# A change to a kernel

A Trainium2 kernel in raw Bass. Each change is traced through the code before it is run; then its result is given, and at the end why.

## The inputs

From the reference program:

~~~python
kernel_name = 'mk_perceiver_d2_seqx_r2_c17fb3'
~~~

The reference program's inputs, by name, type and shape:

~~~text
x: float32 [16, 64, 512]
ctx_1024: float32 [16, 512, 512]
mask_Bx1x1xS2_fk0: float32 [16, 1, 1, 512]
L0_xattn_Wq: float32 [512, 512]
L0_xattn_bq: float32 [512]
L0_xattn_Wk: float32 [512, 512]
L0_xattn_bk: float32 [512]
L0_xattn_Wv: float32 [512, 512]
L0_xattn_bv: float32 [512]
L0_xattn_Wo: float32 [512, 512]
L0_xattn_bo: float32 [512]
L0_attn_key: float32 [4, 512, 512]
L0_attn_value: float32 [4, 512, 512]
L0_attn_time_maa_x: float32 [512]
L0_attn_time_maa_w: float32 [512]
L0_attn_time_maa_k: float32 [512]
L0_attn_time_maa_v: float32 [512]
L0_attn_time_maa_r: float32 [512]
L0_attn_time_maa_w1: float32 [512, 128]
L0_attn_time_maa_w2: float32 [4, 32, 512]
L0_attn_time_decay: float32 [512]
L0_attn_time_decay_w1: float32 [512, 64]
L0_attn_time_decay_w2: float32 [64, 512]
L0_attn_time_faaaa: float32 [8, 64]
L0_attn_W_r: float32 [512, 512]
L0_attn_W_k: float32 [512, 512]
L0_attn_W_v: float32 [512, 512]
L0_attn_W_o: float32 [512, 512]
L0_attn_ln_w: float32 [512]
L0_attn_ln_b: float32 [512]
L0_ffn_w_gate: float32 [1408, 512]
L0_ffn_w_up: float32 [1408, 512]
L0_ffn_w_down: float32 [512, 1408]
L1_attn_q_Wv: float32 [8, 64, 64]
L1_attn_q_Wr: float32 [7, 64, 64]
L1_attn_q_Wl: float32 [7, 64, 64]
L1_attn_q_b: float32 [512]
L1_attn_k_Wv: float32 [8, 64, 64]
L1_attn_k_Wr: float32 [7, 64, 64]
L1_attn_k_Wl: float32 [7, 64, 64]
L1_attn_k_b: float32 [512]
L1_attn_v_Wv: float32 [8, 64, 64]
L1_attn_v_Wr: float32 [7, 64, 64]
L1_attn_v_Wl: float32 [7, 64, 64]
L1_attn_v_b: float32 [512]
L1_attn_o_Wv: float32 [8, 64, 64]
L1_attn_o_Wr: float32 [7, 64, 64]
L1_attn_o_Wl: float32 [7, 64, 64]
L1_attn_o_b: float32 [512]
L1_ffn_w_gate: float32 [2048, 512]
L1_ffn_w_up: float32 [2048, 512]
L1_ffn_w_down: float32 [512, 2048]
~~~

## The kernel

This version passes the check below. Parts that the changes do not touch are left out, as marked.

~~~python
import numpy as np
import concourse.bass as bass
from concourse import mybir
F32 = mybir.dt.float32
BF16 = mybir.dt.bfloat16
I32 = mybir.dt.int32
F32R = mybir.dt.float32r
ALU = mybir.AluOpType
ACT = mybir.ActivationFunctionType
AX = mybir.AxisListType
P = 128
B, T, D = 16, 64, 512
# ... lines 13 to 234 left out
def projected_attention(nc, g, d, w):
# ... lines 236 to 256 left out
        before = n_head // 2 if first else it * (n_body // 2) + (n_head + n_first - n_body) // 2
# ... lines 258 to 274 left out
    with nc.Block() as block:
# ... lines 276 to 347 left out
        def _(pe):
# ... lines 349 to 367 left out
            def scores(par, s):
                for e in range(2):
                    for i in range(2):
                        half, r = s // 2, 2 * (s % 2) + i
                        rows = slice(32 * r, 32 * r + 32)
                        last = nc.tensor.matmul(score[i][e * T:(e + 1) * T, :], w.QS[par][rows, 2 * half + e, :],
                                                w.KT[par][rows, 2 * half + e, :], start=True, stop=True)
                last.then_inc(score_full, 1)
# ... lines 376 to 407 left out
            scores(0, 0)
            def body(it, first, last):
# ... lines 410 to 429 left out
                for u in range(2):
                    for s in range(DOUBLES):
                        u1, s1 = following(u, s)
                        n = b0 * PAIRS + (u * PAIRS + 2 * s)
                        if not (last and u1 == 2):
# ... lines 435 to 438 left out
                            scores(u1 % 2, s1)
# ... lines 440 to 538 left out
        def _(dve):
# ... lines 540 to 573 left out
            def add_out(it, u, s, bank, before):
                t, cols = it + (u // 2 - 1), slice((s - 2) * 256, (s - 1) * 256)
                dve.wait_ge(work_full[bank], before + 1)
                nc.vector.tensor_tensor(g.X[:, t, cols], g.X[:, t, cols], work[bank][:, 0:256], ALU.add).then_inc(x_done, 1)
# ... lines 578 to 618 left out
            def body(it, first, last):
                b0 = it * 2
                uses = bank_uses(first, last)
                for u in range(2):
                    for s in range(DOUBLES):
# ... lines 624 to 640 left out
                        if ("out", u, s) in uses:
                            if s == 2:
                                dve.wait_ge(bias_added, it + u // 2)
                            add_out(it, u, s, *work_bank(it, first, last, ("out", u, s)))
                if last:
                    finish_heads(B - 1, 1)
                    dve.wait_ge(bias_added, TILES)
                    add_out(it, 2, 2, *work_bank(it, first, last, ("out", 2, 2)))
                    add_out(it, 2, 3, *work_bank(it, first, last, ("out", 2, 3)))
# ... lines 650 to 661 left out
def cross_attention(nc, g, d, w):
# ... lines 663 to 677 left out
    with nc.Block() as block:
# ... lines 679 to 719 left out
        def _(pe):
# ... lines 721 to 732 left out
            def scores(k):
                b, s = k // DOUBLES, k % DOUBLES
                half = s // 2
                pe.wait_ge(key_ready, b * CH + 2 * half + 2)
                for e in range(2):
                    c = 2 * half + e
                    for i in range(2):
                        rows = slice(32 * (2 * (s % 2) + i), 32 * (2 * (s % 2) + i) + 32)
                        last = nc.tensor.matmul(score[2 * (k % 2) + i][e * T:(e + 1) * T, :], w.QT[rows, c, b * T:(b + 1) * T],
                                                w.KT[b % 2][rows, c, :], start=True, stop=True)
                last.then_inc(score_full, 1)
# ... lines 744 to 777 left out
            for k in range(2):
                scores(k)
            pe.wait_ge(key_ready, CH)
            for k in range(STEPS):
# ... lines 782 to 785 left out
                if k + 2 < STEPS:
                    scores(k + 2)
# ... lines 788 to 796 left out
        def _(act):
# ... lines 798 to 805 left out
            def heads_copy(b):
                act.wait_ge(half_full, 2 * b + 2)
                nc.scalar.activation(w.headsT[b % 2][:, :], pv[:, 0:256], ACT.Copy).then_inc(heads_out, 1)
# ... lines 809 to 812 left out
            for k in range(STEPS):
# ... lines 814 to 825 left out
                if s == 0 and b > 0:
                    heads_copy(b - 1)
            heads_copy(B - 1)
# ... lines 829 to 1311 left out
    w.weights_loaded, w.zeroed = g.sems.take("sp_weights_loaded"), g.sems.take("sp_zeroed")
    def zeros(pool):
        nc.gpsimd.memset(w.band[0:64, :, :, 192:256], 0.0).then_inc(w.zeroed, 1)
        nc.gpsimd.memset(w.band[64:P, :, :, 0:64], 0.0).then_inc(w.zeroed, 1)
    def loads(sp):
        sp.dma_start(w.sparse[:, :], d.sparse).then_inc(w.weights_loaded, 16)
        for i, name in enumerate("qkvo"):
            for half, win, c0, c1, src, b0 in band_blocks(name, d):
                sp.dma_start(w.band[half * 64:(half + 1) * 64, i, c0:c1, win * 64:(win + 1) * 64],
                             src[b0:b0 + 2 * (c1 - c0) - 1:2].rearrange("c s t -> s c t")).then_inc(w.weights_loaded, 16)
    return loads, zeros
BANK_ORDER = [0, 4, 1, 5, 2, 6, 3, 7]
def sparse_projections(nc, g, w):
    s = lambda n: g.sems.take(f"sp_{n}")
    full, taken, bias_added = s("full"), s("taken"), s("bias_added")
    tokens = lambda j: slice(j // CH * 512, (j // CH + 1) * 512)
    with nc.Block() as block:
        @block.gpsimd
        def _(pool):
            for t in range(TILES):
                nc.gpsimd.tensor_tensor(g.X[:, t, :], g.X[:, t, :], g.rows[:, 3, :], ALU.add).then_inc(bias_added, 1)
        @block.tensor
        def _(pe):
            def from_below(i, j):
                c = j % CH
                return nc.tensor.matmul(g.bank[j][0:64, :], w.band[64:P, i, c - 1, 192:256], g.XNT[64:P, c - 1, tokens(j)],
                                        start=False, stop=True, skip_group_check=True)
            def from_above(i, j):
                c = j % CH
                return nc.tensor.matmul(g.bank[j][64:P, :], w.band[0:64, i, c + 1, 0:64], g.XNT[0:64, c + 1, tokens(j)],
                                        start=False, stop=True, skip_group_check=True)
            pe.wait_ge(w.weights_loaded, 16 * (1 + 4 * 6))
            pe.wait_ge(w.zeroed, 2)
            for i in range(2):
                for n, j in enumerate(BANK_ORDER):
                    if i > 0:
                        pe.wait_ge(taken, n + 1)
                    nc.tensor.matmul(g.bank[j][:, :], w.band[:, i, j % CH, 64:192], g.XNT[:, j % CH, tokens(j)],
                                     start=True, stop=True, skip_group_check=True)
                for k in range(8):
                    last = None
                    if (k + 4) % CH < CH - 1:
                        last = from_above(i, (k + 4) % 8)
                    if k % CH > 0:
                        last = from_below(i, k)
                    if k >= CH:
                        last.then_inc(full, 1)
            for n, j in enumerate(BANK_ORDER):
                pe.wait_ge(taken, 8 + n + 1)
                for c in range(CH):
                    for i, (kc, win, cols) in enumerate(band_terms(c)):
                        last = nc.tensor.matmul(g.bank[j][:, c * P + cols.start:c * P + cols.stop],
                                                g.XNT[:, kc, n * P:(n + 1) * P], w.band[:, 2, kc, win],
                                                start=i == 0, stop=True, skip_group_check=i > 0)
                last.then_inc(full, 1)
        @block.vector
        def _(dve):
            for i, to in enumerate((w.QT, w.kT)):
                for n, j in enumerate(BANK_ORDER):
                    dve.wait_ge(full, CH * i + n // 2 + 1)
                    nc.vector.tensor_scalar(to[:, j % CH, tokens(j)], g.bank[j][:, :], g.columns[:, j % CH, 11 + i:12 + i],
                                            SCALE if i == 0 else 1.0, ALU.add, ALU.mult).then_inc(taken, 1)
            for t, j in enumerate(BANK_ORDER):
                dve.wait_ge(full, 2 * CH + t + 1)
                for e in range(2):
                    rows = slice(e * T, (e + 1) * T)
                    for half in range(2):
                        cols = slice(half * 256, (half + 1) * 256)
                        ins = nc.vector.tensor_tensor(w.VB[half * T:(half + 1) * T, 2 * t + e, :], g.bank[j][rows, cols],
                                                      g.rows[rows, 2, cols], ALU.add)
                ins.then_inc(taken, 1)
GROUPS = B // 4
UNITS = GROUPS * 4
def sparse_attention(nc, g, w):
    s = lambda n: g.sems.take(f"sa_{n}")
    score_full, masked, max_done, shifted, exp_done = s("score_full"), s("masked"), s("max_done"), s("shifted"), s("exp_done")
    sum_done, rinv_done, scaled = s("sum_done"), s("rinv_done"), s("scaled")
    probt_full, probt_ready, heads_full, heads_ready = s("probt_full"), s("probt_ready"), s("heads_full"), s("heads_ready")
    out_full, x_done = s("out_full"), s("x_done")
    score, probt, pv, out = g.bank[0:4], g.bank[4], g.bank[5:7], g.bank[7]
# ... lines 1392 to 1398 stand in the diff
            def subtract_max(v):
                pool.wait_ge(max_done, v + 1)
                nc.gpsimd.tensor_tensor(blocks(prob(v)[:, :]), blocks(prob(v)[:, :]), spread(w.rowmax[v % 4][:, :]),
                                        ALU.subtract).then_inc(shifted, 1)
            def scale(v):
                pool.wait_ge(rinv_done, v + 1)
                nc.gpsimd.tensor_tensor(blocks(prob(v)[:, :]), blocks(prob(v)[:, :]), spread(w.rinv[v % 4][:, :]),
                                        ALU.mult).then_inc(scaled, 1)
            for v in range(UNITS + 2):
                if v < UNITS:
                    subtract_max(v)
                if v >= 2:
                    scale(v - 2)
        @block.tensor
        def _(pe):
            def scores(group):
                pe.wait_ge(masked, 4 * group)
                for half in range(2):
                    for b in range(4):
                        at, tok = b * P + half * T, slice((4 * group + b) * T, (4 * group + b + 1) * T)
                        for e in range(2):
                            for r in range(4):
                                rows = slice(32 * r, 32 * r + 32)
                                last = nc.tensor.matmul(score[r][e * T:(e + 1) * T, at:at + T], w.QT[rows, 2 * half + e, tok],
                                                        w.kT[rows, 2 * half + e, tok], start=True, stop=True)
                last.then_inc(score_full, 1)
            def turn(v):
                pe.wait_ge(scaled, v + 1)
                if v > 0:
                    pe.wait_ge(probt_ready, v)
                for b in range(4):
                    last = nc.tensor.transpose(probt[:, b * P:(b + 1) * P], prob(v)[:, b * P:(b + 1) * P], g.ident[:, :])
                last.then_inc(probt_full, 1)
            def products(v):
                group, r = v // 4, v % 4
                pe.wait_ge(probt_ready, v + 1)
                if r == 0 and group > 0:
                    pe.wait_ge(heads_ready, 2 * group)
                for e in range(2):
                    for b in range(4):
                        for half in range(2):
                            rows = slice(half * T, (half + 1) * T)
                            last = nc.tensor.matmul(pv[half][32 * r:32 * r + 32, (4 * e + b) * T:(4 * e + b + 1) * T],
                                                    w.VB[rows, 4 * group + b, e * P + 32 * r:e * P + 32 * r + 32],
                                                    w.PT[v % 2][rows, b * P + e * T:b * P + (e + 1) * T], start=True, stop=True)
                last.then_inc(heads_full, 1)
            def out_product(t):
                group = t // 2
                pe.wait_ge(heads_ready, 2 * group + 2)
                if t > 0:
                    pe.wait_ge(x_done, t)
                tok = slice(t % 2 * P, (t % 2 + 1) * P)
                for c in range(CH):
                    for i, (kc, win, cols) in enumerate(band_terms(c)):
                        last = nc.tensor.matmul(out[:, c * P + cols.start:c * P + cols.stop], w.headsT[group % 2][:, kc, tok],
                                                w.band[:, 3, kc, win], start=i == 0, stop=True, skip_group_check=i > 0)
# ... lines 1455 to 1468 stand in the diff
                act.wait_ge(heads_full, 4 * group + 4)
                for half in range(2):
                    nc.scalar.activation(w.headsT[group % 2][:, 2 * half:2 * half + 2, :].rearrange("p c n -> p (c n)"),
                                         pv[half][:, :], ACT.Copy).then_inc(heads_ready, 1)
            for v in range(UNITS + STEPS_MORE):
# ... lines 1474 to 1484 stand in the diff
                dve.wait_ge(out_full, t + 1)
                nc.vector.tensor_tensor(g.X[:, t, :], g.X[:, t, :], out[:, :], ALU.add).then_inc(x_done, 1)
            for v in range(UNITS + STEPS_MORE):
                if v < UNITS:
                    dve.wait_ge(score_full, v // 4 + 1)
                    if v >= len(w.prob):
                        dve.wait_ge(probt_full, v - len(w.prob) + 1)
                    nc.vector.tensor_tensor(blocks(prob(v)[:, :]), blocks(score[v % 4][:, :]),
                                            w.sparse[:, :].unsqueeze(1).to_broadcast([P, PAIRS, T]), ALU.add).then_inc(masked, 1)
                    dve.wait_ge(masked, v + 1)
                    nc.vector.tensor_reduce(w.rowmax[v % 4][:, :], blocks(prob(v)[:, :]), AX.X, ALU.max).then_inc(max_done, 1)
                if 2 <= v < UNITS + 2:
                    dve.wait_ge(exp_done, v - 1)
# ... lines 1498 to 1505 stand in the diff
    ones_done, total_full, mean_done = g.sems.take("ones_done"), g.sems.take("total_full"), g.sems.take("mean_done")
    with nc.Block() as block:
        @block.gpsimd
        def _(pool):
            nc.gpsimd.memset(ones, 1.0).then_inc(ones_done, 1)
        @block.tensor
        def _(pe):
            pe.wait_ge(ones_done, 1)
            nc.tensor.matmul(g.bank[0][:, 0:3], ones, g.abs_sum[:, 0:3], start=True, stop=True).then_inc(total_full, 1)
        @block.vector
        def _(dve):
            dve.wait_ge(total_full, 1)
            nc.vector.tensor_scalar(g.mean[:, 0:3], g.bank[0][:, 0:3], 1.0 / (INTER1 * D), 1e-5, ALU.mult,
                                    ALU.max).then_inc(mean_done, 1)
            dve.wait_ge(mean_done, 1)
            nc.vector.reciprocal(g.inv_mean[:, 0:3], g.mean[:, 0:3]).then_inc(mean_done, 1)
def ternary_loads(g, d, w):
    loaded = [g.sems.take(f"tern_loaded{i}") for i in range(3)]
    def loads(sp):
        for i in range(3):
            n = INTER1 if i == 2 else D
            flat = d.ternary[i].rearrange("p n -> (p n)").rearrange("(r n) -> r n", n=n)
            sp.dma_start(w.raw[i][:, :].rearrange("p (r n) -> p r n", n=n),
                         flat.rearrange("(r p) n -> p r n", p=P)).then_inc(loaded[i], 16)
    return loads, loaded
def ternary_weights(nc, g, w, loaded):
    turned = g.sems.take("tern_turned")
    copied = [g.sems.take(f"tern_copied{i}") for i in range(2)]
    PIECES, PIECE = 8, 1024
    def copy(k):
        i, j = k // PIECES, k % PIECES
        src = g.bank[k % 8][:, :].bitcast(BF16)
        if i < 2:
            return ((w.gateT, w.upT)[i][:, :, 2 * j * P:(2 * j + 2) * P].rearrange("p c (r n) -> p r c n", n=P),
                    src.rearrange("p (r c n) -> p r c n", c=CH, n=P))
        return w.downT[:, j % 2 * 8:(j % 2 + 1) * 8, j // 2 * P:(j // 2 + 1) * P], src.rearrange("p (c n) -> p c n", n=P)
    with nc.Block() as block:
        @block.tensor
        def _(pe):
            for k in range(3 * PIECES):
                i, j = k // PIECES, k % PIECES
                if j == 0:
                    pe.wait_ge(loaded[i], 16)
                if k >= 8:
                    pe.wait_ge(copied[k % 2], (k - 8) // 2 + 1)
                bank = g.bank[k % 8][:, :].bitcast(BF16)
                for c in range(PIECE // P):
                    at = j * PIECE + c * P
                    last = nc.tensor.transpose(bank[:, c * P:(c + 1) * P], w.raw[i][:, at:at + P], g.ident16[:, :])
                last.then_inc(turned, 1)
        @block.scalar
        def _(act):
            for k in range(0, 3 * PIECES, 2):
                act.wait_ge(turned, k + 1)
                nc.scalar.activation(*copy(k), ACT.Copy).then_inc(copied[0], 1)
        @block.vector
        def _(dve):
            for k in range(1, 3 * PIECES, 2):
                dve.wait_ge(turned, k + 1)
                nc.vector.tensor_copy(*copy(k)).then_inc(copied[1], 1)
def int8_tokens(nc, g, w):
    s = lambda n: g.sems.take(f"i8x_{n}")
    amax_done, clipped, steps_done, scaled, rounded = s("amax"), s("clipped"), s("steps"), s("scaled"), s("rounded")
    turned, copied = s("turned"), s("copied")
    with nc.Block() as block:
        @block.vector
        def _(dve):
            for t in range(TILES):
                nc.vector.tensor_reduce(w.amax[:, t:t + 1], g.XN[:, t, :], AX.X, ALU.max,
                                        apply_absolute_value=True).then_inc(amax_done, 1)
            dve.wait_ge(amax_done, TILES)
            nc.vector.tensor_scalar(w.xstep[:, :], w.amax[:, :], 1e-5, 1.0 / 127.0, ALU.max, ALU.mult).then_inc(clipped, 1)
            dve.wait_ge(clipped, 1)
            nc.vector.reciprocal(w.xinv[:, :], w.xstep[:, :]).then_inc(steps_done, 1)
            for i in range(2):
                nc.vector.tensor_scalar(w.worth[:, i, :], w.xstep[:, :], g.mean[:, i:i + 1], None, ALU.mult).then_inc(steps_done, 1)
            dve.wait_ge(steps_done, 3)
            for t in range(TILES):
                nc.vector.tensor_scalar(g.XN[:, t, :], g.XN[:, t, :], w.xinv[:, t:t + 1], 127.0, ALU.mult,
                                        ALU.min).then_inc(scaled, 1)
# ... lines 1586 to 1935 left out
~~~

## The check

Each version is built for the chip and then run in the instruction-level simulator with its race detector on. The run must end, and the outputs must be finite and agree with the reference within bounds. A version can fail by a data race, a semaphore race, a deadlock, NaN or inf, wrong values, a read of memory that it has not written, or a refusal by the build. The simulator fills memory that was never written with NaN and refuses most reads of bytes that still belong to an earlier tile.

## Change 1, to the kernel above

~~~diff
--- before.py
+++ after.py
@@ -1392,7 +1392,7 @@
     blocks = lambda ap: ap.rearrange("p (h k) -> p h k", k=T)
     spread = lambda ap: ap.unsqueeze(2).to_broadcast([P, PAIRS, T])
     prob = lambda v: w.prob[v % len(w.prob)]
-    STEPS_MORE = 6
+    STEPS_MORE = 8
     with nc.Block() as block:
         @block.gpsimd
         def _(pool):
@@ -1455,14 +1455,14 @@
                 last.then_inc(out_full, 1)
             scores(0)
             for v in range(UNITS + STEPS_MORE):
-                if v % 4 == 3 and v // 4 + 1 < GROUPS:
-                    scores(v // 4 + 1)
+                if v >= 8 and v % 2 == 0:
+                    out_product(v // 2 - 4)
                 if 2 <= v < UNITS + 2:
                     turn(v - 2)
+                if v % 4 == 2 and v // 4 + 1 < GROUPS:
+                    scores(v // 4 + 1)
                 if 3 <= v < UNITS + 3:
                     products(v - 3)
-                if v >= 8 and v % 4 < 2:
-                    out_product(2 * (v // 4 - 2) + v % 4)
         @block.scalar
         def _(act):
             def heads_copy(group):
@@ -1474,11 +1474,11 @@
                 if 3 <= v < UNITS + 3:
                     act.wait_ge(probt_full, v - 2)
                     nc.scalar.activation(w.PT[(v - 3) % 2][:, :], probt[:, :], ACT.Copy).then_inc(probt_ready, 1)
+                if v >= 7 and v % 4 == 3:
+                    heads_copy(v // 4 - 1)
                 if v < UNITS:
                     act.wait_ge(shifted, v + 1)
                     nc.scalar.activation(prob(v)[:, :], prob(v)[:, :], ACT.Exp).then_inc(exp_done, 1)
-                if v >= 7 and v % 4 == 3:
-                    heads_copy(v // 4 - 1)
         @block.vector
         def _(dve):
             def add_out(t):
@@ -1498,8 +1498,8 @@
                     nc.vector.tensor_reduce(w.rowsum[v % 4][:, :], blocks(prob(v - 2)[:, :]), AX.X, ALU.add).then_inc(sum_done, 1)
                     dve.wait_ge(sum_done, v - 1)
                     nc.vector.reciprocal(w.rinv[(v - 2) % 4][:, :], w.rowsum[v % 4][:, :]).then_inc(rinv_done, 1)
-                if v >= 8 and v % 4 < 2:
-                    add_out(2 * (v // 4 - 2) + v % 4)
+                if v >= 9 and v % 2 == 1:
+                    add_out((v - 9) // 2)
 R1 = INTER1 // 512
 IC1 = INTER1 // P
 def ternary_means(nc, g, ones):
~~~

### Trace

1. Hunks in order.
 - `STEPS_MORE` goes from 6 to 8, which lengthens every `range(UNITS + STEPS_MORE)` loop on tensor, scalar and vector.
 - Tensor: `out_product` (bank 7, headsT, `out_full`) moves to the head of the trip at even v >= 8. `scores` (banks 0-3, `score_full`) moves from v%4==3 to v%4==2, after `turn`.
 - Scalar: `heads_copy` (banks 5-6, headsT, `heads_ready`) moves ahead of the Exp.
 - Vector: `add_out` (g.X, bank 7, `x_done`) runs at odd v >= 9.

2. Constants: B=16 gives GROUPS=4 and UNITS=16. The loops run v=0..23, where before they ran 0..21. The token rows B*T=1024 make 8 tiles, so t must run 0..7.

3. Do the new out indices cover the tiles? `out_product(v // 2 - 4)` gives v=8→0, v=16→4, v=22→7. `add_out((v - 9) // 2)` gives v=9→0, v=15→3, v=23→7. Each tile is covered once, so these agree.

4. Can the earlier `scores` hang? At v=2 tensor does `turn(0)` and then waits `masked` >= 4. The vector engine's fourth mask is in its trip 3, and its trip 2 needs only exp_done 1. The slot wait `probt_full, v - len(w.prob) + 1` depends on a left-out length. With at least 3 slots it asks for no more than 1 here, which `turn(0)` has given. At v=10, scores(3) waits masked 12. Vector trip 11 then asks for at most 9 with 3 slots, and turn(8) just gave 9. Banks 0-3 are rewritten only after all masks of the previous group, so the wait also covers the reads.

5. Bank 7: out_product(t) waits `x_done` t. For t=1 at v=10, add_out(0) sits in vector trip 9, whose wait out_full 1 comes from tensor v=8. For t=7 at v=22, add_out(6) is in vector trip 21. This is ordered and has no cycle.

6. headsT: out_product(0) at v=8 waits heads_ready 2, from heads_copy(0) in scalar trip 7, which waits heads_full 4, from products(3) at tensor v=6. heads_copy(2) in trip 15 overwrites headsT[0]. It waits heads_full 12, whose last increment is products(11) at v=14, issued after out_product(1) at v=10. The Trainium skill's TensorE page says matmuls start and complete in program order, so those reads are finished.

7. pv banks: products(4) at v=7 waits heads_ready 2. heads_copy(0) in scalar trip 7 first passes the PT copy's wait probt_full 5, met by turn(4) at tensor v=6. Moving it before Exp adds a wait for heads_full 4, already produced at v=6, so no cycle arises. PT[(v-3)%2] is rewritten after turn(v-3), which follows products(v-5) on the tensor queue.

8. Does the longer loop suit the scalar engine? Its guard is `if v >= 7 and v % 4 == 3:` with `heads_copy(v // 4 - 1)` and no upper bound. The trips are v=7→0, 11→1, 15→2, 19→3. Formerly the loop ended at v=21, so that was all. Now v=23 is included, since 23 % 4 = 3, and it calls heads_copy(23 // 4 - 1) = heads_copy(4), a fifth group that does not exist.

9. What does heads_copy(4) wait for? `act.wait_ge(heads_full, 4 * group + 4)` is heads_full >= 20. The increment is `last.then_inc(heads_full, 1)` in `products`, called under `3 <= v < UNITS + 3`, that is v=3..18, so 16 times. The count stops at 16. Could another guard or increment intervene? The loop header is directly followed by the printed hunk, and the `if` is not nested in another condition. No other printed line in this phase raises heads_full.

10. The other longer-loop bodies: `turn`, `products`, masks, Exp and the sum branch all have upper bounds. `scores` is bounded by `v // 4 + 1 < GROUPS`; v=22 fails it. Only heads_copy runs past its range.

11. Weighing: steps 3 to 7 find no earlier race on the printed lines. Tensor and vector can finish tiles 0..7, since out_product(7) needs only heads_ready 8. The scalar engine then stands at heads_full >= 20 with the semaphore at 16, on every schedule. The block cannot end, so the forecast is a hang in this attention phase.

Verdict before the run: it deadlocks (chance of passing: 2 in 100).

### Result

The version deadlocked.

~~~text
DeadlockException: Deadlock detected!
simulate(): machine quiescent with 7 timeline(s) still parked — deadlock:
  The program has branches, so an instruction said to be still to come may never run.
  Core 0: ACT is stuck at I-12997 (Activation, kernel.py:1471): sa_heads_full (Sem124) is 16 and must be >= 20. Everything found on this core that adds to it has run; PE I-12893 (Matmult, kernel.py:1441) is the last in program order.
  Core 0: PL is stuck at I-13168 (EventSemaphore, just before kernel.py:51): barrier_Pool_Activation_PE_DVE_SP_gather (Sem96) is 3 and must be >= 4. ACT I-13159 (Drain, just after kernel.py:1471) would add 1, but comes 3 instructions after I-12997, where ACT is stuck; 28 more instructions would add to it.
  Core 0: PE is stuck at I-13162 (EventSemaphore, just after kernel.py:1453): barrier_Pool_Activation_PE_DVE_SP_release (Sem97) is 0 and must be >= 1. PL I-13169 (EventSemaphore, just before kernel.py:51) would add 4, but comes 1 instruction after I-13168, where PL is stuck; 7 more instructions would add to it.
  Core 0: DVE is stuck at I-13164 (EventSemaphore, just after kernel.py:1486): barrier_Pool_Activation_PE_DVE_SP_release (Sem97) is 0 and must be >= 1. PL I-13169 (EventSemaphore, just before kernel.py:51) would add 4, but comes 1 instruction after I-13168, where PL is stuck; 7 more instructions would add to it.
  ... the rest is left out
~~~

## Trying a fix

Steps 8 and 9 found this fault: ACT stuck at kernel.py:1471, `sa_heads_full` 16 against 20, is `heads_copy(4)` on trip 23. The PL, PE and DVE lines are barrier waits behind it. An upper bound on `heads_copy` is needed; `STEPS_MORE = 8` must stay for `add_out(7)`.

~~~diff
--- before.py
+++ after.py
@@ -1475,5 +1475,5 @@
                     act.wait_ge(probt_full, v - 2)
                     nc.scalar.activation(w.PT[(v - 3) % 2][:, :], probt[:, :], ACT.Copy).then_inc(probt_ready, 1)
-                if v >= 7 and v % 4 == 3:
+                if 7 <= v < UNITS + 4 and v % 4 == 3:
                     heads_copy(v // 4 - 1)
                 if v < UNITS:
~~~

The bound `UNITS + 4` is 20, so trips 7, 11, 15 and 19 copy groups 0 to 3 and trip 23 copies nothing. The largest wait on `heads_full` becomes 16, and `heads_ready` ends at 8, which `out_product(7)` needs. Tensor and vector had already reached the closing barrier. The remaining risk is a fault in a later phase or in values that the hang hid; the orders of bank 7 and `headsT` hold on recount. Chance of passing: 95 in 100.

The patched version passed the check.

The pass confirms that stopping `heads_copy` at group 3 cures the hang; no second fault showed behind it, and the patched version was not run on a chip. The patch removes a surplus call and its wait, so it adds no order and gives up no part of the change. Bounding the group inside the guard, by `v // 4 - 1 < GROUPS`, would serve as well. The hunks of the change were not tested one by one.

## Why change 1 failed

The deciding rule comes from the code's arithmetic: a wait above the total of all increments never ends, whatever the schedule. The same open guard stands in the passing kernel, where nothing but the range, ending at 21, kept it off a fifth group. By that arithmetic a chip would hang too; it was not run there.

The trace in hindsight. The forecast of a deadlock was right, and steps 8 and 9 decided it. Step 4 rests on an assumption of at least 3 slots, because the length of `w.prob` is left out. The message shows PE and DVE stopped only at the closing barrier, so the moved `scores`, `out_product` and `add_out` did not block them. The patched version's pass showed no fault in the orderings of steps 5 to 7 under the simulator; it proves nothing about a chip.

To carry over. When a shared loop bound grows, evaluate every guard at each newly added trip, and compare the largest value that the code under it waits for with the sum of all increments of that semaphore.
